# A change to a kernel

A Trainium2 kernel in raw Bass. Each change is traced through the code before it is run; then its result is given, and at the end why.

## The inputs

The reference program's inputs, by name, type and shape:

~~~text
L0_attn_hidden_states: float32 [16, 256, 128]
L0_attn_Wq: float32 [128, 128]
L0_attn_Wk: float32 [128, 128]
L0_attn_Wv: float32 [128, 128]
L0_attn_Wg: float32 [128, 128]
L0_attn_Wo: float32 [128, 128]
L0_attn_sk_w1: float32 [128, 16]
L0_attn_sk_w2: float32 [16, 256]
L0_attn_sk_b2: float32 [256]
L0_attn_sv_w1: float32 [128, 16]
L0_attn_sv_w2: float32 [16, 256]
L0_attn_sv_b2: float32 [256]
L0_attn_gnorm_w: float32 [32]
L0_ffn_router_ln_w: float32 [128]
L0_ffn_router_ln_b: float32 [128]
L0_ffn_router_w: float32 [128, 8]
L0_ffn_router_b: float32 [8]
L0_ffn_exp_ln_w: float32 [8, 128]
L0_ffn_exp_ln_b: float32 [8, 128]
L0_ffn_w1: float32 [8, 128, 512]
L0_ffn_b1: float32 [8, 512]
L0_ffn_w2: float32 [8, 512, 128]
L0_ffn_b2: float32 [8, 128]
L0_ffn_out_ln_w: float32 [128]
L0_ffn_out_ln_b: float32 [128]
L0_c: float32 [16, 128]
L0_wmod: float32 [128, 768]
~~~

## The kernel

This version passes the check below. Parts that the changes do not touch are left out, as marked.

~~~python
import numpy as np
from contextlib import ExitStack
import concourse.bass as bass
from concourse import mybir
F32 = mybir.dt.float32
BF16 = mybir.dt.bfloat16
U32 = mybir.dt.uint32
ACT = mybir.ActivationFunctionType
ALU = mybir.AluOpType
AX = mybir.AxisListType
P = 128
NB = 16
T = 256
D = 128
H = 4
HD = D // H
M = 64
# ... lines 18 to 33 left out
STEPS = 12
NS = -(-(NC2 + NE - 1) // STEPS) * STEPS
NROUND = NS // STEPS
GROUPS = [(b, b + 1) for b in range(0, NB - 2, 2)] + [(NB - 2,), (NB - 1,)]
def build(nc, inp, out):
    with ExitStack() as ctx:
        def sb(name, shape, dt=F32):
            return ctx.enter_context(nc.sbuf_tensor(name, shape, dt))
# ... lines 42 to 48 stand in the diff
        low1 = sb("low1", [P, 2 * LOW])
        low2 = sb("low2", [P, 4, P])
        cosT, sinT = sb("cosT", [P, T]), sb("sinT", [P, T])
        ident = sb("ident", [P, P])
        headmean = sb("headmean", [P, P])
# ... lines 54 to 84 left out
        ctx = ExitStack()
# ... lines 86 to 93 left out
        iota_j = sb("iota_j", [1, NS])
        mv1 = sb("mv1", [P, 2, 2]); st1 = sb("st1", [P, 2, 6]); ve1 = sb("ve1", [P, 2]); rs1 = sb("rs1", [P, 2])
        mv2 = sb("mv2", [P, 2, 2]); st2 = sb("st2", [P, 2, 6]); ve2 = sb("ve2", [P, 2]); rs2 = sb("rs2", [P, 2])
        mv3 = sb("mv3", [P, 2, 2]); st3 = sb("st3", [P, 2, 6]); ve3 = sb("ve3", [P, 2]); rs3 = sb("rs3", [P, 2])
# ... lines 98 to 106 stand in the diff
        g_sb, eg = sb("g_sb", [P, 2, T]), sb("eg", [P, 2, T])
        gate = sb("gate", [P, 4, T])
        wkT = sb("wkT", [P, 2, 2, T])
        wvT = sb("wvT", [P, 4, 2, T])
        z = sb("z", [P, 2, 4, T])
        r0 = sb("r0", [P, 4, T])
        rz = sb("rz", [P, 2, 4, T])
        wk_tok = sb("wk_tok", [P, 2, 2, H * M])
        S_sb = sb("S_sb", [P, 3, 512])
        A_sb = sb("A_sb", [P, 3, 512])
        eps_col = sb("eps_col", [P, 1])[:]
# ... lines 118 to 130 stand in the diff
            xhat_rdy ropemul_rdy lg2_rdy  lgsub_rdy t1_rdy on_rdy  rsum_rdy clip_rdy z_rdy
            set_route pad_fill pad_st endrow_rdy bt_rdy wb_st oh_rdy rank_mm slot_rdy xs_st tot_mm table_rdy
            rstd1_rdy gate_rdy wob_rdy rstd2_rdy s_masked rope_rdy rstd3_rdy a_masked egc_rdy pnorm_rdy dve_chain""".split()
        S = {n: sem(n) for n in names}
        def need(eng, name, batch):
            if isinstance(batch, int) and not 0 <= batch < NB:
                return
            eng.wait_ge(S[name], batch + 1)
        def need_apart(eng, name, batch):
            eng.wait_ge(S["vec_tp"], 1)
            need(eng, name, batch)
        def live(batch):
            return not isinstance(batch, int) or 0 <= batch < NB
# ... lines 144 to 146 left out
        def group_ending(batch):
            for g, group in enumerate(GROUPS):
# ... lines 149 to 151 left out
        SENT = {b: group[-1] + 5 + (n if group[-1] < NB - 3 else 0) for group in GROUPS for n, b in enumerate(group)}
        def columns(g):
            return 4 * len(GROUPS[g])
        def group_tiles(g):
            return slice(2 * GROUPS[g][0], 2 * GROUPS[g][-1] + 2)
# ... lines 157 to 165 left out
        block = ctx.enter_context(nc.Block())
        @block.sync
        def _(sp):
            xv = inp["x"].rearrange("b (c p) d -> p (b c) d", p=P)
            sp.dma_start(x_sb[:, 0:4, :], xv[:, 0:4, :]).then_inc(S["ld_x0"], 16)
            sp.wait_ge(S["ld_c"], 16)
            for dst, name in ((Wq, "Wq"), (Wk, "Wk")):
                sp.dma_start(dst[:], inp[name]).then_inc(S["ld_qk"], 16)
            for dst, name in ((Wqr, "Wq"), (Wkr, "Wk")):
                dv = dst[:].rearrange("p (h two c) -> p h two c", h=H, two=2)
                sv = inp[name].rearrange("p (h two c) -> p h two c", h=H, two=2)
                for half in range(2):
                    sp.dma_start(dv[:, :, half, :], sv[:, :, 1 - half, :]).then_inc(S["ld_qk"], 16)
            for dst, name in ((Wv, "Wv"), (Wg, "Wg"), (Wo, "Wo"), (cosT, "cosT"), (sinT, "sinT"), (routw, "router_w")):
                sp.dma_start(dst[:], inp[name]).then_inc(S["ld_w"], 16)
            sp.dma_start(low1[:, 0:LOW], inp["sk_w1"]).then_inc(S["ld_w"], 16)
            sp.dma_start(low1[:, LOW:2 * LOW], inp["sv_w1"]).then_inc(S["ld_w"], 16)
            sp.dma_start(rbias[:], inp["router_b"].partition_broadcast(P)).then_inc(S["ld_w"], 16)
            sp.dma_start(x_sb[:, 4:NT, :], xv[:, 4:NT, :]).then_inc(S["ld_x"], 16)
            sp.dma_start(bt_sb[:, :, B2 - FF:B2 - FF + D], inp["b2"].rearrange("e d -> (e d)").partition_broadcast(P).rearrange("p (e d) -> p e d", e=NE)).then_inc(S["ld_b2"], 16)
            sp.dma_start(w2s[:], inp["w2"].rearrange("e (c p) d -> p e c d", p=P)).then_inc(S["ld_ffn"], 16)
            sp.wait_ge(S["mod_rdy"], 2)
            sp.dma_start(mod_dram, mod_rows[:]).then_inc(S["mod_st"], 16)
            sp.wait_ge(S["mod_st"], 16)
            sp.wait_ge(S["ld_b2"], 16)
# ... lines 191 to 213 left out
        def _(pool):
            def gate_step(a, k):
                need(pool, "sig_rdy", a)
                nc.gpsimd.tensor_tensor(gate[:, k, :], g_sb[:, k % 2, :], eg[:, k % 2, :], ALU.mult).then_inc(S["gate_rdy"], 1)
# ... lines 218 to 234 stand in the diff
            nc.gpsimd.memset(ones_b[:], 1.0)
            nc.gpsimd.memset(keep[:], 1.0).then_inc(S["set_route"], 1)
            pool.wait_ge(S["set_route"], 1)
            nc.gpsimd.iota(padrow[:, :, D], pattern=[[2 * P, 2 * NE]], base=SPARE, channel_multiplier=2, **small)
            nc.gpsimd.memset(padrow[:, :, D + 1], -1.0)
            nc.gpsimd.affine_select(out=upper[:], in_=upper[:], compare_op=ALU.is_ge, fill=0.0, base=0,
                                    pattern=[[-1, P]], channel_multiplier=1)
            nc.gpsimd.memset(keep[:, :, 0], 0.0)
            nc.gpsimd.iota(iota_e[:], pattern=[[1, NE]], base=0, channel_multiplier=0, **small)
            nc.gpsimd.iota(bt_sb[:, :, EXPERT - FF], pattern=[[1, NE]], base=0, channel_multiplier=0, **small)
            nc.gpsimd.iota(iota_j[:], pattern=[[1, NS]], base=0, channel_multiplier=0, **small)
            nc.gpsimd.iota(ebase[:], pattern=[[REGION, NE]], base=1 - P, channel_multiplier=0, **small)
            nc.gpsimd.memset(onehot[:, 0, :, 0], 0.0)
            nc.gpsimd.iota(region_base[:], pattern=[[REGION // P, NE], [0, CMAX]], base=0, channel_multiplier=0, **small)
            nc.gpsimd.iota(xrow[:, :, D], pattern=[[2, NT]], base=0, channel_multiplier=NC2, **small).then_inc(S["set_route"], 1)
# ... lines 250 to 259 left out
            def iteration(i, k):
                a, b, c, e, d = i, i - 1, i - 2, i - 3, i - 4
                kb, kc, ke, kd = (k - 1) % 4, (k - 2) % 4, (k - 3) % 4, (k - 4) % 4
# ... lines 263 to 265 left out
                if live(b):
                    gate_step(b, kb)
                if live(c):
                    pool.wait_ge(S[f"modb_ld{kc}"], slot_loads(c, kc))
                    if isinstance(c, int) and c == 0:
                        pool.wait_ge(S["vec_rdy"], 2)
                    need(pool, "out_mm", c - 2)
# ... lines 273 to 282 stand in the diff
                    nc.gpsimd.tensor_tensor(rs2[:], ve2[:], halves[:], ALU.pow).then_inc(S["rstd2_rdy"], 1)
# ... lines 284 to 294 stand in the diff
                if live(e):
                    need(pool, "ve3_rdy", e)
# ... lines 297 to 306 stand in the diff
                        v = lgs[:, kb % 2, tile, :].rearrange("p (h m) -> p h m", h=H)
# ... lines 308 to 320 stand in the diff
        @block.scalar
        def _(act):
            act.wait_ge(S["set_zero"], 1)
            rows = ((R_C, NB, "c"), (R_LNW, NE, "exp_ln_w"), (R_LNB, NE, "exp_ln_b"), (R_B1, NE * NC, "b1"), (R_RW, 1, "router_ln_w"), (R_RB, 1, "router_ln_b"))
            for r, n, name in rows:
# ... lines 326 to 328 left out
                act.dma_start(vec_rows[r:r + n, :], src).then_inc(S["ld_c" if name == "c" else "ld_rows"], 16)
            act.dma_start(vec_rows[R_GN:R_GN + 1, :].rearrange("o (h c) -> o h c", h=H),
                          inp["gnorm_w"].unsqueeze(0).unsqueeze(1).broadcast_to([1, H, HD])).then_inc(S["ld_rows"], 16)
            act.dma_start(wmod[:], inp["wmod"]).then_inc(S["ld_wmod"], 16)
            nc.scalar.preload_act_table_set("natural_log_exp_and_others")
            act.wait_ge(S["vec_rdy"], 1)
            nc.scalar.activation(cT[:, 1, :], cT[:, 0, :], ACT.Exp, scale=-1.0).then_inc(S["silu_e"], 1)
            for n, w2, bias in ((0, "sk_w2", "sk_b2"), (1, "sv_w2", "sv_b2")):
                act.dma_start(low2[n * LOW:(n + 1) * LOW, 2 * n:2 * n + 2, :],
                              inp[w2].rearrange("r (a c) -> r a c", a=2)).then_inc(S["low2_ld"], 16)
                act.dma_start(low2[2 * LOW:2 * LOW + 1, 2 * n:2 * n + 2, :],
                              inp[bias].unsqueeze(0).rearrange("o (a c) -> o a c", a=2)).then_inc(S["low2_ld"], 16)
            def iteration(i, k):
                a, b, c, e, d = i, i - 1, i - 2, i - 3, i - 4
                kb, kc, kd = (k - 1) % 4, (k - 2) % 4, (k - 4) % 4
                if live(b):
                    need(act, "wkT_tp", b)
                    need(act, "lg_mm", b - 2)
                    nc.scalar.copy(wk_tok[:, kb % 2, :, :], b3[:].rearrange("p (c n) -> p c n", c=2)).then_inc(S["wk_tok_rdy"], 1)
                if live(e):
                    need(act, "ms_mm", e)
                    need(act, "t1_rdy", e - 1)
                    nc.scalar.activation(rs[:], b6[:, 0:T], ACT.Ln, bias=eps_col).then_inc(S["rsln_rdy"], 1)
                    need(act, "rsln_rdy", e)
                    nc.scalar.activation(rs[:], rs[:], ACT.Exp, scale=-0.5).then_inc(S["rs_rdy"], 1)
                if live(b):
                    need(act, "z_rdy", b)
                    need(act, "rz_rdy", b - 1)
                    nc.scalar.activation(r0[:], z[:, kb % 2, :, :], ACT.Ln).then_inc(S["lnz_rdy"], 1)
# ... lines 358 to 360 left out
                if live(a):
                    if isinstance(a, int) and a == 0:
                        act.wait_ge(S["mod_rdy"], 1)
                    need(act, "xT_tp", a)
                    need(act, "glt_mm", a - 2)
                    nc.scalar.activation(hT[:, k % 2, :], b3[:, 0:T], ACT.Identity, bias=saT[:, bass.ds(a, 1)],
                                         scale=caT[:, bass.ds(a, 1)]).then_inc(S["hT_rdy"], 1)
                if live(d):
# ... lines 369 to 380 stand in the diff
                    nc.scalar.copy(v_tok[:, k, :, :], b3[:, 0:T].rearrange("p (c n) -> p c n", c=2)).then_inc(S["v_rdy"], 1)
                if live(d):
                    need(act, "rlog_mm", d)
                    nc.scalar.copy(rlog[:, bass.ds(d * 2, 2), :], b3[:, T:T + 2 * NE].rearrange("p (c n) -> p c n", c=2)).then_inc(S["rlog_rdy"], 1)
                if live(a):
                    need(act, "glt_mm", a)
                    need(act, "skv_mm", a - 2)
                    nc.scalar.copy(lT[0:2 * LOW, k % 2, :], b3[0:2 * LOW, T:2 * T]).then_inc(S["lT_rdy"], 1)
                if live(a):
                    need(act, "gate_rdy", a - 2)
# ... lines 391 to 403 stand in the diff
                if live(a):
                    need(act, "skv_mm", a)
                    need(act, "a_mm", a - 4)
                    nc.scalar.activation(wkT[:, k % 2, :, :], b4[:].rearrange("p (c n) -> p c n", c=2), ACT.Exp).then_inc(S["wkexp_rdy"], 1)
                    nc.scalar.activation(wvT[:, k, :, :], b5[:].rearrange("p (c n) -> p c n", c=2), ACT.Exp).then_inc(S["wexp_rdy"], 1)
                if live(c):
                    need(act, "oT_mm", c)
                    need(act, "ms_mm", c - 1)
# ... lines 412 to 424 left out
        def _(dve):
# ... lines 426 to 432 left out
                ins.then_inc(S["dve_chain"], 1)
                return chain[0]
            link(nc.vector.memset(vec_rows[:], 0.0))
            nc.vector.memset(low2[:], 0.0).then_inc(S["set_zero"], 1)
# ... lines 437 to 444 stand in the diff
            link(nc.vector.tensor_copy(vecT[:, 0:NROW], b3[:, 0:NROW]))
            nc.vector.tensor_copy(cT[:, 0, :], vecT[:, R_C:R_C + NB]).then_inc(S["vec_rdy"], 1)
            dve.wait_ge(S["silu_e"], 1)
            link(nc.vector.tensor_scalar(cT[:, 1, :], cT[:, 1, :], 1.0, None, ALU.add))
            link(nc.vector.reciprocal(cT[:, 2, :], cT[:, 1, :]))
            nc.vector.tensor_tensor(cT[:, 3, :], cT[:, 0, :], cT[:, 2, :], ALU.mult).then_inc(S["silu_rdy"], 1)
            dve.wait_ge(S["mod_mm"], 1)
            nc.vector.tensor_copy(saT[:], b3[:, 0:NB])
            nc.vector.tensor_scalar(caT[:], b3[:, NB:2 * NB], 1.0, None, ALU.add).then_inc(S["mod_rdy"], 1)
            def modulation_rows():
                for n, m in ((0, GA), (1, GB)):
                    g = b7[0:NB, m * D:(m + 1) * D]
                    link(nc.vector.tensor_copy(mod_tmp[:, n, 0, :], g))
                    link(nc.vector.scalar_tensor_tensor(out=mod_tmp[:, n, 1, :], in0=mod_tmp[:, n, 0, :], scalar=-1.0,
                                                        in1=mod_tmp[:, n, 0, :], op0=ALU.mult, op1=ALU.max))
                    nc.vector.tensor_scalar(mod_tmp[:, n, 1, :], mod_tmp[:, n, 1, :], 0.25, None, ALU.max)
                    link(nc.vector.tensor_scalar(mod_tmp[:, n, 0, :], mod_tmp[:, n, 0, :], 0.0, 2.0, ALU.is_ge, ALU.mult))
                    nc.vector.scalar_tensor_tensor(out=mod_rows[:, m * D:(m + 1) * D], in0=mod_tmp[:, n, 0, :], scalar=-1.0,
                                                   in1=mod_tmp[:, n, 1, :], op0=ALU.add, op1=ALU.mult)
                nc.vector.tensor_copy(mod_rows[:, SB_ * D:(SB_ + 1) * D], b7[0:NB, SB_ * D:(SB_ + 1) * D])
                nc.vector.tensor_scalar(mod_rows[:, CB * D:(CB + 1) * D], b7[0:NB, CB * D:(CB + 1) * D], 1.0, None,
                                        ALU.add).then_inc(S["mod_rdy"], 1)
# ... lines 467 to 470 left out
            def ln_moments(st, mv, ve, n):
# ... lines 472 to 474 left out
                nc.vector.tensor_scalar(ve[:], mv[:, :, 1], EPS, None, ALU.add).then_inc(S[f"ve{n}_rdy"], 1)
# ... lines 476 to 479 left out
            def normalize(dst2, src2, mv, r):
                for tile in range(2):
                    last = nc.vector.tensor_scalar(dst2[tile], src2[tile], mv[:, tile, 0:1], r[:, tile:tile + 1],
                                                   ALU.subtract, ALU.mult)
# ... lines 484 to 486 left out
            def choose(g):
                tiles, n, buf, w = group_tiles(g), columns(g) // 2, g % 2, columns(g)
# ... lines 489 to 507 left out
                if w == CMAX:
                    scanned = [t[:].rearrange("p e c -> p (e c)") if t is keep else t[:, buf].rearrange("p e c -> p (e c)") for t in (seen, keep, onehot)]
                    nc.vector.tensor_tensor_scan(scanned[0], scanned[1], scanned[2], 0.0, ALU.mult, ALU.add).then_inc(S["oh_rdy"], 1)
# ... lines 511 to 517 left out
            def place(g):
                buf, w = g % 2, columns(g)
# ... lines 520 to 522 left out
                nc.vector.tensor_reduce(slot_f[:, 0:w], ranks[:, :, 0:w].rearrange("p e c -> p c e"), AX.X, ALU.add).then_inc(S["dve_chain"], 1)
# ... lines 524 to 526 left out
            def iteration(i, k):
                a, b, c, e = i, i - 1, i - 2, i - 3
                kb, kc, ke = (k - 1) % 4, (k - 2) % 4, (k - 3) % 4
                if live(a):
                    if isinstance(a, int) and a == 0:
                        dve.wait_ge(S["ld_x0"], 16)
                    if isinstance(a, int) and a == 2:
                        dve.wait_ge(S["ld_x"], 16)
                    sums1 = ln_sums([x_tile(a, 0), x_tile(a, 1)], st1)
                if live(b):
                    need(dve, "clip_rdy", b)
                    for j in range(4):
                        w = wkT[:, kb % 2, j, :] if j < 2 else wvT[:, kb, j - 2, :]
                        last = nc.vector.tensor_tensor_scan(z[:, kb % 2, j, :], ones[:], w, 0.0, ALU.mult, ALU.add)
# ... lines 541 to 546 left out
                if live(e):
                    need(dve, "rs_rdy", e)
                    nc.vector.tensor_tensor(onT1[:], b7[:, 0:T], rs[:], ALU.mult).then_inc(S["t1_rdy"], 1)
                if live(e):
                    need(dve, "t1_rdy", e)
                    need(dve, "gate_rdy", e)
                    nc.vector.tensor_tensor(onT[:, ke % 2, :], onT1[:], gate[:, ke, :], ALU.mult).then_inc(S["on_rdy"], 1)
                if live(a):
                    need(dve, "rstd1_rdy", a)
                    need(dve, "xT_tp", a - 2)
                    normalize([xn[:, k % 2, t, :] for t in range(2)], [x_tile(a, 0), x_tile(a, 1)], mv1, rs1).then_inc(S["xn_rdy"], 1)
                    if isinstance(a, int) and a == 0:
                        modulation_rows()
                        dve.wait_ge(S["ld_w"], 16 * N_W)
                        nc.vector.tensor_scalar(Wog[:], Wo[:], vecT[:, R_GN:R_GN + 1], None, ALU.mult)
                        nc.vector.tensor_scalar(routwg[:], routw[:], vecT[:, R_RW:R_RW + 1], None, ALU.mult).then_inc(S["vec_rdy"], 1)
                        dve.wait_ge(S["rb_mm"], 1)
                        nc.vector.tensor_tensor(rbias[:], b6[:, 0:NE], rbias[:], ALU.add).then_inc(S["rb_rdy"], 1)
# ... lines 565 to 568 left out
                if live(b):
                    need(dve, "r0_rdy", b)
                    last = nc.vector.tensor_tensor(z[:, kb % 2, :, :], z[:, kb % 2, :, :], r0[:], ALU.mult)
                    nu = mark(last)
                if live(e):
                    need(dve, "out_mm", e)
                    xe = x_sb[:, bass.ds(e * 2, 2), :]
                    nc.vector.tensor_tensor(xe, xe, b7[:, 0:T].rearrange("p (c n) -> p c n", c=2), ALU.add).then_inc(S["x1_rdy"], 1)
# ... lines 577 to 589 stand in the diff
                if live(a):
                    need(dve, "qk_mm", a)
                    need(dve, "rope_rdy", a - 2)
                    for n, bank in ((0, b4), (2, b5)):
                        nc.vector.tensor_tensor(rot[:, k % 2, n, :], bank[:, 0:T], cosT[:], ALU.mult)
                        last = nc.vector.tensor_tensor(rot[:, k % 2, n + 1, :], bank[:, T:2 * T], sinT[:], ALU.mult)
                    last.then_inc(S["ropemul_rdy"], 1)
                if live(b):
                    dve.wait_ge(S["dve_chain"], nu)
                    nc.vector.scalar_tensor_tensor(out=rz[:, kb % 2, :, :], in0=z[:, kb % 2, :, :], scalar=-2.0, in1=r0[:],
                                                   op0=ALU.add, op1=ALU.mult).then_inc(S["rz_rdy"], 1)
                if live(e):
# ... lines 602 to 605 left out
                    link(nc.vector.tensor_tensor(h2a[:], xn2[:], cb, ALU.mult))
                    nc.vector.tensor_tensor(h2[:], h2a[:], sbb, ALU.add).then_inc(S["h2_rdy"], 1)
                if live(b):
                    need(dve, "lg_mm", b)
                    need(dve, "lgtok_tp", b - 2)
                    need(dve, "rz_rdy", b)
                    nc.vector.scalar_tensor_tensor(out=lg2[:, kb % 2, :, :], in0=b7[:].rearrange("p (c n) -> p c n", c=2),
                                                   scalar=-float(HD) ** -0.5, in1=rz[:, kb % 2, 0:2, :],
                                                   op0=ALU.mult, op1=ALU.mult).then_inc(S["lg2_rdy"], 1)
                if live(e):
                    need_apart(dve, "h2_rdy", e)
                    ln_stats([h2[:, t, :] for t in range(2)], st3, mv3, ve3, 3)
                if live(b):
                    need(dve, "lgtok_tp", b)
                    need(dve, "pT_tp", b - 2)
                    lgv = b6[:].rearrange("p (g m) -> p g m", m=M)
                    link(nc.vector.tensor_reduce(mx[:].rearrange("p c h -> p (c h)"), lgv, AX.X, ALU.max))
                    nc.vector.tensor_tensor(lgs[:, kb % 2, :, :].rearrange("p c (h m) -> p (c h) m", h=H), lgv,
                                            mx[:].rearrange("p c h -> p (c h)").unsqueeze(2).broadcast_to([P, 2 * H, M]),
# ... lines 625 to 631 left out
                if live(b):
                    need(dve, "pexp_rdy", b)
                    need(dve, "pnorm_rdy", b - 1)
                    sums = mark(nc.vector.tensor_reduce(mx[:].rearrange("p c h -> p (c h)"),
                                                        lgs[:, kb % 2, :, :].rearrange("p c (h m) -> p (c h) m", h=H), AX.X, ALU.add))
                if live(a):
                    for w, exp_done, done in ((wkT[:, k % 2, :, :], "wkexp_rdy", "wkclip_rdy"), (wvT[:, k, :, :], "wexp_rdy", "clip_rdy")):
# ... lines 639 to 649 left out
            nc.vector.tensor_copy(endrow[:], b6[0:1, 0:NE]).then_inc(S["endrow_rdy"], 1)
            link(tt(count_i[:], b6[0:1, 0:NE], ebase[:], ALU.subtract))
            link(ts(count_i[:], count_i[:], 7, None, ALU.logical_shift_right))
            link(ts(ntile[:], count_i[:], 1.0, None, ALU.max))
            link(nc.vector.tensor_tensor_scan(tend[:], ones[0:1, 0:NE], ntile[:], 0.0, ALU.mult, ALU.add))
            link(ts(jump[:], ntile[:], -1.0, float(REGION // P), ALU.mult, ALU.add))
            link(tt(past[:], iota_j[:].unsqueeze(1).broadcast_to([1, NE, NS]), tend[:].unsqueeze(2).broadcast_to([1, NE, NS]), ALU.is_ge))
            link(nc.vector.tensor_reduce(exp_f[:], past[:].rearrange("p e s -> p s e"), AX.X, ALU.add))
            link(tt(past[:], past[:], jump[:].unsqueeze(2).broadcast_to([1, NE, NS]), ALU.mult))
            nc.vector.tensor_scalar(exp_i[:], exp_f[:], float(NE - 1), None, ALU.min)
            link(nc.vector.tensor_reduce(row_f[:], past[:].rearrange("p e s -> p s e"), AX.X, ALU.add))
            link(tt(row_f[:], row_f[:], iota_j[:], ALU.add))
            ts(row_i[:], row_f[:], float(P), None, ALU.mult).then_inc(S["table_rdy"], 1)
# ... lines 663 to 669 stand in the diff
            tp(b3[:, 0:P], vec_rows[:], ident[:]).then_inc(S["vec_tp"], 1)
            pe.wait_ge(S["silu_rdy"], 1)
            pe.wait_ge(S["ld_wmod"], 16)
            mm(b3[:, 0:NB], wmod[:, 0:D], cT[:, 3, :], start=True, stop=True)
            mm(b3[:, NB:2 * NB], wmod[:, D:2 * D], cT[:, 3, :], start=True, stop=True)
            mm(b7[0:NB, :], cT[:, 3, :], wmod[:, 2 * D:6 * D], start=True, stop=True).then_inc(S["mod_mm"], 1)
            pe.wait_ge(S["ld_qk"], 16 * N_QK)
            pe.wait_ge(S["set_dve"], 1)
            pe.wait_ge(S["mod_rdy"], 1)
            def rank(g):
                buf, w = g % 2, columns(g)
                o = b7[:, T:T + NE * w].rearrange("p (e c) -> p e c", e=NE)
                pe.wait_ge(S["oh_rdy"], g + 1)
                mm(o, ones_b[:], seen[:, buf, :, 1:1 + w], start=True, stop=False)
                mm(o, ones_b[:], region_base[:, :, 0:w], start=False, stop=False)
                mm(o, upper[:], onehot[:, buf, :, 1:1 + w], start=False, stop=True).then_inc(S["rank_mm"], 1)
            def iteration(i, k):
                a, b, c, e, d = i, i - 1, i - 2, i - 3, i - 4
                kb, kc, ke, kd = (k - 1) % 4, (k - 2) % 4, (k - 3) % 4, (k - 4) % 4
                if live(b):
                    need(pe, "wkclip_rdy", b)
                    need(pe, "eg_rdy", b)
                    for ch in range(2):
                        for pair in range(2):
                            last = tp(b3[:, ch * T + pair * P:ch * T + (pair + 1) * P],
                                      wkT[:, kb % 2, pair, ch * P:(ch + 1) * P], ident[:])
                    last.then_inc(S["wkT_tp"], 1)
# ... lines 697 to 702 left out
                if live(e):
                    need(pe, "sq_rdy", e)
                    need(pe, "lgsub_rdy", c)
                    need(pe, "px_rdy", e)
                    mm(b6[:, 0:T], headmean[:], sq[:], start=True, stop=True).then_inc(S["ms_mm"], 1)
# ... lines 708 to 718 stand in the diff
                    if isinstance(d, int):
                        need(pe, "rlog_rdy", d - 1)
                    for tile in range(2):
                        last = tp(b3[:, T + tile * P:T + (tile + 1) * P], xrow[:, 2 * d + tile, 0:D], ident[:])
                    last.then_inc(S["xhatT_tp"], 1)
                if live(a):
                    need(pe, "xn_rdy", a)
                    need(pe, "wk_tok_rdy", b)
                    for tile in range(2):
                        last = tp(b3[:, tile * P:(tile + 1) * P], xn[:, k % 2, tile, :], ident[:])
                    last.then_inc(S["xT_tp"], 1)
                if live(e):
                    need(pe, "on_rdy", e)
                    need(pe, "wob_rdy", e)
                    if group_ending(i - 5) is not None:
                        pe.wait_ge(S["slot_rdy"], group_ending(i - 5) + 1)
                    for tile in range(2):
                        last = mm(b7[:, tile * D:(tile + 1) * D], onT[:, ke % 2, tile * P:(tile + 1) * P], Wob[:, ke % 2, :],
                                  start=True, stop=True)
                    last.then_inc(S["out_mm"], 1)
                if live(c):
                    need(pe, "pnorm_rdy", c)
                    need(pe, "rsln_rdy", c - 1)
                    for pair in range(2):
                        for tile in range(2):
                            last = tp(b6[:, pair * T + tile * P:pair * T + (tile + 1) * P],
                                      lgs[:, kc % 2, tile, pair * P:(pair + 1) * P], ident[:])
                    last.then_inc(S["pT_tp"], 1)
                if live(a):
# ... lines 748 to 750 left out
                    for bank, w, wr in ((b4, Wq, Wqr), (b5, Wk, Wkr)):
                        mm(bank[:, 0:T], w[:], hh, start=True, stop=True)
                        last = mm(bank[:, T:2 * T], wr[:], hh, start=True, stop=True)
                    last.then_inc(S["qk_mm"], 1)
                if live(d):
                    need(pe, "xhatT_rdy", d)
                    for tile in range(2):
                        last = mm(b3[:, T + tile * NE:T + (tile + 1) * NE], xhatT[:, kd % 2, tile * P:(tile + 1) * P], routwg[:],
                                  start=True, stop=True)
                    last.then_inc(S["rlog_mm"], 1)
                if live(a):
                    if isinstance(a, int) and a == 0:
                        pe.wait_ge(S["ld_w"], 16 * N_W)
                        pe.wait_ge(S["low2_ld"], 64)
                        mm(b6[:, 0:NE], vecT[:, R_RB:R_RB + 1].broadcast_to([P, P]), routw[:], start=True, stop=True).then_inc(S["rb_mm"], 1)
                    need(pe, "xhatT_rdy", d)
                    for tile in range(2):
                        last = mm(b3[:, tile * D:(tile + 1) * D], hT[:, k % 2, tile * P:(tile + 1) * P], Wv[:], start=True, stop=True)
                    last.then_inc(S["v_mm"], 1)
                if live(b):
                    need(pe, "s_masked", b)
                    need(pe, "wk_tok_rdy", b)
                    need(pe, "x1_rdy", e)
                    for pair in range(2):
                        for ch in range(2):
                            for half in range(2):
# ... lines 777 to 784 stand in the diff
                    need(pe, "v_rdy", a)
                    need(pe, "rlog_rdy", d)
                    mm(b3[0:2 * LOW, T:2 * T], low1[:], hT[:, k % 2, :], start=True, stop=True)
                    mm(b3[:, 0:T], Wg[:], hT[:, k % 2, :], start=True, stop=True).then_inc(S["glt_mm"], 1)
# ... lines 789 to 801 stand in the diff
                    for tile in range(2):
                        for pair in range(2):
                            last = tp(b6[:, tile * T + pair * P:tile * T + (pair + 1) * P],
                                      lg2[:, kb % 2, pair, tile * P:(tile + 1) * P], ident[:])
                    last.then_inc(S["lgtok_tp"], 1)
                if live(a):
                    need(pe, "lT_rdy", a)
                    need(pe, "ropemul_rdy", a)
                    for n in range(4):
                        last = mm((b4, b5)[n // 2][:, (n % 2) * T:(n % 2 + 1) * T], low2[:, n, :], lT[:, k % 2, :], start=True, stop=True)
                    last.then_inc(S["skv_mm"], 1)
                if live(c):
                    need(pe, "a_masked", c)
                    need(pe, "lg2_rdy", b)
# ... lines 816 to 822 stand in the diff
                if isinstance(i, int):
                    if i == 0:
                        pe.wait_ge(S["mod_rdy"], 2)
            pipeline(pe, iteration)
            pe.wait_ge(S["slot_rdy"], len(GROUPS) - 1)
            rank(len(GROUPS) - 1)
            g = len(GROUPS) - 1
            mm(b6[:, 0:NE], ones_b[:], seen[:, g % 2, :, columns(g)], start=True, stop=False)
            mm(b6[:, 0:NE], ones_b[:], region_base[:, :, 0], start=False, stop=True).then_inc(S["tot_mm"], 1)
        ctx.close()
        ctx = outer
        LAG_T, LAG_U, LAG_D, LAG_S = 3, 4, 5, 7
# ... lines 835 to 918 left out
        def _(pool):
            nc.gpsimd.memset(halves4[:], -0.5).then_inc(S["f_halves"], 1)
            pool.wait_ge(S["f_halves"], 1)
            def step(n, k):
                kk = (k - LAG_S) % STEPS
                if has_tile(n, k - LAG_S):
                    need_tile(pool, "idxr_rdy", n, k - LAG_S)
                    need_tile(pool, "y_rdy", n, k - LAG_S)
                    nc.gpsimd.indirect_dma_start(y_dram, bass.IndirectOffsetOnAxis(idxr[:, kk % RING["scat"]:kk % RING["scat"] + 1], 0),
                                                 y[:, kk % RING["scat"], :], None).then_inc(S[f"scat{kk % RING['scat']}"], 16)
            for j in range(NS + LAG_S):
                step(j // STEPS, j % STEPS)
            for g in range(NG + 2):
# ... lines 932 to 936 left out
                if g >= 2:
# ... lines 938 to 940 left out
                    nc.gpsimd.tensor_tensor(xg_, xg_, yo[:, g % 2], ALU.add).then_inc(S["out_rdy"], 1)
        @block.scalar
        def _(act):
# ... lines 944 to 947 left out
            def step(n, k):
                if has_tile(n, k - LAG_U):
                    kk = (k - LAG_U) % STEPS
# ... lines 951 to 977 left out
        def _(dve):
# ... lines 979 to 990 left out
            dve.wait_ge(S["ld_ffn"], 16)
            dve.wait_ge(S["table_rdy"], 1)
            def step(n, k):
                if has_tile(n, k - LAG_T):
                    kk = (k - LAG_T) % STEPS
# ... lines 996 to 999 left out
                    nc.vector.scalar_tensor_tensor(out=idxr[:, s:s + 1], in0=xg[:, g, D + 1:D + 2], scalar=wbg[:, r, EXPERT:EXPERT + 1],
                                                   in1=xg[:, g, D:D + 1], op0=ALU.not_equal, op1=ALU.add).then_inc(S["idxr_rdy"], 1)
                    need_tile(dve, "up_mm", n, k - LAG_T - 2)
                    need_tile(dve, "tile_tp", n, k - LAG_T)
                    ts(xgT[:, kk % 2, :], tile_bank[kk % 2][:, 0:P], wbg[:, r, LNW:LNW + 1], wbg[:, r, LNB:LNB + 1], ALU.mult, ALU.add).then_inc(S["xgT_rdy"], 1)
                    e = dve.value_load(at(exp_i, n, k - LAG_T), min_val=0, max_val=NE - 1)
                    need_tile(dve, "down_mm", n, k - LAG_T - 2)
                    nc.vector.tensor_copy(w2c[:, kk % 2], w2s[:, bass.ds(e, 1), :, :].squeeze(1)).then_inc(S["w2c_rdy"], 1)
                if has_tile(n, k - LAG_D):
                    kk = (k - LAG_D) % STEPS
                    need_ring(dve, "scat", n, k - LAG_D - RING["scat"])
                    need_tile(dve, "down_mm", n, k - LAG_D)
                    tt(y[:, kk % RING["scat"], :], down_bank[kk % 2][:, 0:D], wbg[:, kk % RING["wb"], B2:B2 + D], ALU.add).then_inc(S["y_rdy"], 1)
            def output_factors(n, b0, w):
                gv = gbb[:, bass.ds(b0, w), :]
                tt(outw[:, bass.ds(b0, w), :], gv, olw[:].unsqueeze(1).broadcast_to([P, w, D]), ALU.mult)
                tt(gv, gv, olb[:].unsqueeze(1).broadcast_to([P, w, D]), ALU.mult).then_inc(S["outb_rdy"], 1)
                dve.wait_ge(S["outb_rdy"], n)
                xv = x_sb[:, bass.ds(b0 * 2, 2 * w), :].rearrange("p (b c) d -> p b c d", c=2)
                tt(xv, xv, gv.unsqueeze(2).broadcast_to([P, w, 2, D]), ALU.add).then_inc(S["f_fin"], 1)
# ... lines 1020 to 1026 left out
            for g in range(NG + 1):
# ... lines 1028 to 1035 left out
                if g >= 1:
                    dve.wait_ge(S["rs4_rdy"], g)
                    nc.vector.scalar_tensor_tensor(out=nmr[:, (g - 1) % 2, :], in0=mv4[:, (g - 1) % 2, :, 0], scalar=-1.0, in1=rs4[:, (g - 1) % 2, :],
                                                   op0=ALU.mult, op1=ALU.mult).then_inc(S["nmr_rdy"], 1)
# ... lines 1040 to 1044 left out
                if g < NG:
# ... lines 1046 to 1050 left out
                    ts(ve4[:], mv4[:, g % 2, :, 1], EPS, None, ALU.add).then_inc(S["ve4_rdy"], 1)
                if g >= 1:
# ... lines 1053 to 1057 left out
                    tt(v(yo[:, (g - 1) % 2]), v(yn[:]), outw[:, b0:b0 + GROUP // 2, :].unsqueeze(2).broadcast_to([P, GROUP // 2, 2, D]), ALU.mult).then_inc(S["yo_rdy"], 1)
        @block.tensor
        def _(pe):
            mm = nc.tensor.matmul
            def step(n, k):
                if has_tile(n, k - LAG_T):
                    kk = k - LAG_T
                    need_tile(pe, "xgT_rdy", n, kk - 2)
                    need_ring(pe, "gath", n, kk)
                    nc.tensor.transpose(tile_bank[kk % 2][:, 0:P], xg[:, kk % RING["gath"], 0:D], ident[:]).then_inc(S["tile_tp"], 1)
                if has_tile(n, k - LAG_U):
                    kk = k - LAG_U
# ... lines 1070 to 1075 left out
                if has_tile(n, k - LAG_D):
                    kk = k - LAG_D
# ... lines 1078 to 1090 left out
def rope_tables():
    half = HD // 2
# ... lines 1093 to 1108 left out
~~~

## The check

Each version is built for the chip and then run in the instruction-level simulator with its race detector on. The run must end, and the outputs must be finite and agree with the reference within bounds. A version can fail by a data race, a semaphore race, a deadlock, NaN or inf, wrong values, a read of memory that it has not written, or a refusal by the build. The simulator fills memory that was never written with NaN and refuses most reads of bytes that still belong to an earlier tile.

## Change 1, to the kernel above

~~~diff
--- before.py
+++ after.py
@@ -42,7 +42,8 @@
         outer = ctx
         def sem(name):
             return outer.enter_context(nc.semaphore(name))
-        banks = [ctx.enter_context(nc.psum_tensor(f"bank{i}", [P, 512], F32)) for i in range(8)]
+        sa_ps = ctx.enter_context(nc.psum_tensor("sa_ps", [P, 3, 512], F32))
+        banks = [sa_ps[:, i, :] for i in range(3)] + [ctx.enter_context(nc.psum_tensor(f"bank{i}", [P, 512], F32))[:] for i in range(3, 8)]
         b3, b4, b5, b6, b7 = banks[3:]
         x_sb = sb("x_sb", [P, NT, D])
         Wq, Wqr, Wk, Wkr, Wv, Wg, Wo, Wog = [sb(n, [P, D]) for n in ("Wq", "Wqr", "Wk", "Wkr", "Wv", "Wg", "Wo", "Wog")]
@@ -98,9 +99,7 @@
         xn = sb("xn", [P, 2, 2, D])
         hT = sb("hT", [P, 2, T])
         rot = sb("rot", [P, 2, 4, T])
-        Qx = sb("Qx", [P, 2, H, T])
-        qT = sb("qT", [P, T])
-        headmask = sb("headmask", [P, H, 2])
+        qT = sb("qT", [P, 2, T])
         kT = sb("kT", [P, 2, T])
         lT = sb("lT", [P, 2, T])
         v_tok = sb("v_tok", [P, 4, 2, D])
@@ -118,13 +117,13 @@
         lg2 = sb("lg2", [P, 2, 2, T])
         mx = sb("mx", [P, 2, H]); rsum = sb("rsum", [P, 2, H])
         lgs = sb("lgs", [P, 2, 2, H * M])
-        Px = sb("Px", [P, 2, H, T])
+        Px = sb("Px", [P, 2, 2, T])
         sq = sb("sq", [P, T]); rs = sb("rs", [P, T]); onT1 = sb("onT1", [P, T]); onT = sb("onT", [P, 2, T])
         Wob = sb("Wob", [P, 2, D])
         xn2 = sb("xn2", [P, 2, D]); h2 = sb("h2", [P, 2, D]); h2a = sb("h2a", [P, 2, D])
         xhatT = sb("xhatT", [P, 2, T])
-        names = """ld_x0 ld_x ld_qk ld_w ld_c ld_wmod ld_rows ld_ffn ld_b2 set_pool set_dve set_zero low2_ld vec_tp vec_rdy silu_e silu_rdy mod_mm mod_rdy mod_st q_rdy modb_ld0 modb_ld1 modb_ld2 modb_ld3
-            wkT_tp out_mm pT_tp s_mm s_mm01 a_mm01 wkexp_rdy wkclip_rdy s_copied01 a_copied01 xT_tp xhatT_tp qk_mm v_mm rlog_mm lg_mm a_mm glt_mm lgtok_tp oT_mm skv_mm ms_mm
+        names = """ld_x0 ld_x ld_qk ld_w ld_c ld_wmod ld_rows ld_ffn ld_b2 set_pool set_dve set_zero low2_ld vec_tp vec_rdy silu_e silu_rdy mod_mm mod_rdy mod_st modb_ld0 modb_ld1 modb_ld2 modb_ld3
+            wkT_tp out_mm pT_tp s_mm s_mm012 a_mm012 wkexp_rdy wkclip_rdy xT_tp xhatT_tp qk_mm v_mm rlog_mm lg_mm a_mm glt_mm lgtok_tp oT_mm skv_mm ms_mm
             lnz_rdy r0_rdy wk_tok_rdy s_copied hT_rdy xhatT_rdy v_rdy rlog_rdy a_copied lT_rdy eg_rdy sq_rdy wexp_rdy pexp_rdy
             rb_mm rb_rdy  rsln_rdy rs_rdy sigln_rdy sig_rdy
               ve1_rdy xn_rdy px_rdy  rz_rdy x1_rdy   ve2_rdy   h2_rdy   ve3_rdy
@@ -218,17 +217,15 @@
             nc.gpsimd.memset(ident[:], 1.0).then_inc(S["set_pool"], 1)
             nc.gpsimd.memset(headmean[:], 1.0 / HD).then_inc(S["set_pool"], 1)
             nc.gpsimd.memset(halves[:], -0.5).then_inc(S["set_pool"], 1)
-            nc.gpsimd.memset(headmask[:], 1.0).then_inc(S["set_pool"], 1)
-            pool.wait_ge(S["set_pool"], 4)
+            pool.wait_ge(S["set_pool"], 3)
             nc.gpsimd.affine_select(out=ident[:], in_=ident[:], compare_op=ALU.is_equal, fill=0.0, base=0,
                                     pattern=[[-1, P]], channel_multiplier=1).then_inc(S["set_pool"], 1)
-            for n, hm in enumerate((headmean[:].rearrange("p (h c) -> p h c", h=H), headmask[:])):
-                w = hm.shape[2]
-                nc.gpsimd.affine_select(out=hm, in_=hm, compare_op=ALU.is_ge, fill=0.0, base=0,
-                                        pattern=[[-HD, H], [0, w]], channel_multiplier=1).then_inc(S["set_pool"], 1)
-                pool.wait_ge(S["set_pool"], 6 + 2 * n)
-                nc.gpsimd.affine_select(out=hm, in_=hm, compare_op=ALU.is_ge, fill=0.0, base=HD - 1,
-                                        pattern=[[HD, H], [0, w]], channel_multiplier=-1).then_inc(S["set_pool"], 1)
+            hm = headmean[:].rearrange("p (h c) -> p h c", h=H)
+            nc.gpsimd.affine_select(out=hm, in_=hm, compare_op=ALU.is_ge, fill=0.0, base=0,
+                                    pattern=[[-HD, H], [0, HD]], channel_multiplier=1).then_inc(S["set_pool"], 1)
+            pool.wait_ge(S["set_pool"], 5)
+            nc.gpsimd.affine_select(out=hm, in_=hm, compare_op=ALU.is_ge, fill=0.0, base=HD - 1,
+                                    pattern=[[HD, H], [0, HD]], channel_multiplier=-1).then_inc(S["set_pool"], 1)
             small = dict(allow_small_or_imprecise_dtypes=True)
             nc.gpsimd.memset(padrow[:], 0.0)
             nc.gpsimd.memset(upper[:], -1.0)
@@ -273,10 +270,8 @@
                     nc.gpsimd.tensor_tensor(Wob[:, kc % 2, :], Wog[:], modb[:, kc, GA * D:(GA + 1) * D],
                                             ALU.mult).then_inc(S["wob_rdy"], 1)
                 if live(b):
-                    need_apart(pool, "s_copied01", b)
-                    causal01(S_sb)
-                    need_apart(pool, "s_copied", b)
-                    causal2(S_sb, "s_masked")
+                    need(pool, "s_copied", b)
+                    causal(S_sb, "s_masked")
                 scatter_some(i, 0)
                 if live(e):
                     need(pool, "ve2_rdy", e)
@@ -284,11 +279,7 @@
                 if live(a):
                     need(pool, "ropemul_rdy", a)
                     need(pool, "s_mm", a - 2)
-                    nc.gpsimd.tensor_tensor(qT[:], rot[:, k % 2, 0, :], rot[:, k % 2, 1, :], ALU.add).then_inc(S["q_rdy"], 1)
-                if live(a):
-                    need_apart(pool, "q_rdy", a)
-                    for h in range(H):
-                        nc.gpsimd.tensor_scalar(Qx[:, k % 2, h, :], qT[:], headmask[:, h, 0:1], 1.0, ALU.mult, ALU.mult)
+                    nc.gpsimd.tensor_tensor(qT[:, k % 2, :], rot[:, k % 2, 0, :], rot[:, k % 2, 1, :], ALU.add)
                     nc.gpsimd.tensor_tensor(kT[:, k % 2, :], rot[:, k % 2, 2, :], rot[:, k % 2, 3, :],
                                             ALU.add).then_inc(S["rope_rdy"], 1)
                 scatter_some(i, 1)
@@ -297,10 +288,8 @@
                     nc.gpsimd.tensor_tensor(rs3[:], ve3[:], halves[:], ALU.pow).then_inc(S["rstd3_rdy"], 1)
                 scatter_some(i, 2)
                 if live(c):
-                    need_apart(pool, "a_copied01", c)
-                    causal01(A_sb)
-                    need_apart(pool, "a_copied", c)
-                    causal2(A_sb, "a_masked")
+                    need(pool, "a_copied", c)
+                    causal(A_sb, "a_masked")
                 if live(b):
                     need(pool, "rsum_rdy", b)
                     for tile in range(2):
@@ -308,13 +297,12 @@
                         last = nc.gpsimd.tensor_tensor(v, v, rsum[:, tile, :].unsqueeze(2).broadcast_to([P, H, M]), ALU.mult)
                     last.then_inc(S["pnorm_rdy"], 1)
                 scatter_some(i, 3)
-            def causal01(buf):
-                d = buf[:, 0:2, :].rearrange("p two (h t) -> p (two h) t", h=2)[:, :, 0:P]
-                nc.gpsimd.affine_select(out=d, in_=d, compare_op=ALU.is_ge, fill=0.0, base=0, pattern=[[0, H], [1, P]], channel_multiplier=-1)
-            def causal2(buf, name):
-                d = buf[:, 2, :].rearrange("p (h t) -> p h t", h=H)
-                nc.gpsimd.affine_select(out=d, in_=d, compare_op=ALU.is_ge, fill=0.0, base=0, pattern=[[0, H], [1, P]],
-                                        channel_multiplier=-1).then_inc(S[name], 1)
+            def causal(buf, name):
+                d = buf[:].rearrange("p n (b t) -> p n b t", t=P)
+                for blocks in (d[:, :, 0:3:2, :], d[:, 0:2, 3, :]):
+                    last = nc.gpsimd.affine_select(out=blocks, in_=blocks, compare_op=ALU.is_ge, fill=0.0, base=0,
+                                                   pattern=[[0, n] for n in blocks.shape[1:-1]] + [[1, P]], channel_multiplier=-1)
+                last.then_inc(S[name], 1)
             pipeline(pool, iteration)
             for column in range(4):
                 scatter(NB - 1, column)
@@ -369,12 +357,8 @@
                     need(act, "xhatT_tp", d)
                     nc.scalar.copy(xhatT[:, kd % 2, :], b3[:, T:2 * T]).then_inc(S["xhatT_rdy"], 1)
                 if live(b):
-                    need(act, "s_mm01", b)
-                    for n in range(2):
-                        last = nc.scalar.copy(S_sb[:, n, :], banks[n][:])
-                    last.then_inc(S["s_copied01"], 1)
                     need(act, "s_mm", b)
-                    nc.scalar.copy(S_sb[:, 2, :], banks[2][:]).then_inc(S["s_copied"], 1)
+                    nc.scalar.copy(S_sb[:], sa_ps[:]).then_inc(S["s_copied"], 1)
                 if live(a):
                     need(act, "v_mm", a)
                     need(act, "oT_mm", a - 4)
@@ -391,13 +375,9 @@
                     nc.scalar.copy(g_sb[:, k % 2, :], b3[:, 0:T])
                     nc.scalar.activation(eg[:, k % 2, :], b3[:, 0:T], ACT.Exp, scale=-1.0).then_inc(S["eg_rdy"], 1)
                 if live(c):
-                    need(act, "a_mm01", c)
+                    need(act, "a_mm", c)
                     need(act, "oT_mm", c - 2)
-                    for n in range(2):
-                        last = nc.scalar.copy(A_sb[:, n, :], banks[n][:])
-                    last.then_inc(S["a_copied01"], 1)
-                    need(act, "a_mm", c)
-                    nc.scalar.copy(A_sb[:, 2, :], banks[2][:]).then_inc(S["a_copied"], 1)
+                    nc.scalar.copy(A_sb[:], sa_ps[:]).then_inc(S["a_copied"], 1)
                 if live(b):
                     need(act, "lgsub_rdy", b)
                     nc.scalar.activation(lgs[:, kb % 2, :, :], lgs[:, kb % 2, :, :], ACT.Exp).then_inc(S["pexp_rdy"], 1)
@@ -437,8 +417,6 @@
             nc.vector.memset(ones[:], 1.0)
             nc.vector.memset(sq[:], 1.0)
             nc.vector.memset(eps_col, EPS)
-            nc.vector.memset(Qx[:], 0.0)
-            nc.vector.memset(Px[:], 0.0)
             link(nc.vector.memset(lT[:], 0.0))
             nc.vector.memset(lT[2 * LOW:2 * LOW + 1, :, :], 1.0).then_inc(S["set_dve"], 1)
             dve.wait_ge(S["vec_tp"], 1)
@@ -577,13 +555,8 @@
                 if live(c):
                     need(dve, "pT_tp", c)
                     need(dve, "a_mm", c - 2)
-                    for pair in range(2):
-                        for half in range(2):
-                            q = slice(half * M, (half + 1) * M)
-                            last = nc.vector.scalar_tensor_tensor(
-                                out=Px[q, kc % 2, 2 * pair + half, :], in0=b6[q, pair * T:(pair + 1) * T], scalar=-1.0,
-                                in1=rz[q, kc % 2, 2 + pair, :], op0=ALU.mult, op1=ALU.mult)
-                    last.then_inc(S["px_rdy"], 1)
+                    nc.vector.scalar_tensor_tensor(out=Px[:, kc % 2, :, :], in0=b6[:].rearrange("p (c n) -> p c n", c=2), scalar=-1.0,
+                                                   in1=rz[:, kc % 2, 2:4, :], op0=ALU.mult, op1=ALU.mult).then_inc(S["px_rdy"], 1)
                 if live(e):
                     need_apart(dve, "x1_rdy", e)
                     ln_stats([x_tile(e, 0), x_tile(e, 1)], st2, mv2, ve2, 2)
@@ -663,7 +636,30 @@
         @block.tensor
         def _(pe):
             mm, tp = nc.tensor.matmul, nc.tensor.transpose
-            pe.wait_ge(S["set_pool"], 9)
+            def causal_blocks(product):
+                for s, t, cols in ((0, slice(0, T), slice(0, T)), (1, slice(P, T), slice(T, T + P))):
+                    for h in range(3):
+                        last = product(h, s, t, sa_ps[:, h, cols])
+                return last
+            def causal_rest(product):
+                for n, s, t in ((0, 0, slice(0, P)), (2, 0, slice(P, T)), (1, 1, slice(P, T))):
+                    last = product(3, s, t, sa_ps[:, n, T + P:2 * T])
+                return last
+            def scores(k):
+                def product(h, s, t, o):
+                    d = slice(h * HD, (h + 1) * HD)
+                    return mm(o, kT[d, k % 2, s * P:(s + 1) * P], qT[d, k % 2, t], start=True, stop=True)
+                return product
+            def reads(k):
+                def product(h, s, t, o):
+                    m = slice((h % 2) * M, (h % 2 + 1) * M)
+                    return mm(o, wvT[m, k, h // 2, s * P:(s + 1) * P], Px[m, k % 2, h // 2, t], start=True, stop=True)
+                return product
+            def causal_part(buf, h, ch):
+                if h < 3:
+                    return buf[:, h, 0:T] if ch == 0 else buf[:, h, T:T + P]
+                return buf[:, 0:3:2, T + P:2 * T] if ch == 0 else buf[:, 1, T + P:2 * T]
+            pe.wait_ge(S["set_pool"], 6)
             pe.wait_ge(S["set_route"], 2)
             pe.wait_ge(S["ld_c"], 16)
             pe.wait_ge(S["ld_rows"], 16 * 6)
@@ -708,11 +704,7 @@
                 if live(b):
                     need(pe, "rope_rdy", b)
                     need(pe, "a_copied", b - 2)
-                    kk = kT[:, kb % 2, :]
-                    for n in range(2):
-                        last = mm(banks[n][:], kk[:, 0:P], Qx[:, kb % 2, 2 * n:2 * n + 2, :], start=True, stop=True)
-                    last.then_inc(S["s_mm01"], 1)
-                    mm(banks[2][:], kk[:, P:T], Qx[:, kb % 2, :, P:T], start=True, stop=True).then_inc(S["s_mm"], 1)
+                    causal_blocks(scores(kb)).then_inc(S["s_mm012"], 1)
                 if live(d):
                     need(pe, "xhat_rdy", d)
                     need(pe, "wk_tok_rdy", b)
@@ -727,6 +719,9 @@
                     for tile in range(2):
                         last = tp(b3[:, tile * P:(tile + 1) * P], xn[:, k % 2, tile, :], ident[:])
                     last.then_inc(S["xT_tp"], 1)
+                if live(b):
+                    need(pe, "s_mm012", b)
+                    causal_rest(scores(kb)).then_inc(S["s_mm"], 1)
                 if live(e):
                     need(pe, "on_rdy", e)
                     need(pe, "wob_rdy", e)
@@ -777,8 +772,7 @@
                                 h = 2 * pair + half
                                 w = wk_tok[:, kb % 2, ch, h * M:(h + 1) * M]
                                 o = b7[half * M:(half + 1) * M, pair * T + ch * P:(pair + 1) * T]
-                                r = S_sb[:, pair, half * T:(half + 1) * T] if ch == 0 else \
-                                    S_sb[:, 2, h * P:(h + 1) * P]
+                                r = causal_part(S_sb, h, ch)
                                 last = mm(o, w, r, start=ch == 0, stop=ch == 1)
                     last.then_inc(S["lg_mm"], 1)
                 if live(a):
@@ -789,13 +783,7 @@
                 if live(c):
                     need(pe, "px_rdy", c)
                     need(pe, "s_copied", b)
-                    for pair in range(2):
-                        last = mm(banks[pair][:], wvT[:, kc, pair, 0:P], Px[:, kc % 2, 2 * pair:2 * pair + 2, :], start=True, stop=True)
-                    last.then_inc(S["a_mm01"], 1)
-                    for pair in range(2):
-                        last = mm(banks[2][:, pair * T:(pair + 1) * T], wvT[:, kc, pair, P:T],
-                                  Px[:, kc % 2, 2 * pair:2 * pair + 2, P:T], start=True, stop=True)
-                    last.then_inc(S["a_mm"], 1)
+                    causal_blocks(reads(kc)).then_inc(S["a_mm012"], 1)
                 if live(b):
                     need(pe, "lg2_rdy", b)
                     need(pe, "px_rdy", c)
@@ -804,6 +792,9 @@
                             last = tp(b6[:, tile * T + pair * P:tile * T + (pair + 1) * P],
                                       lg2[:, kb % 2, pair, tile * P:(tile + 1) * P], ident[:])
                     last.then_inc(S["lgtok_tp"], 1)
+                if live(c):
+                    need(pe, "a_mm012", c)
+                    causal_rest(reads(kc)).then_inc(S["a_mm"], 1)
                 if live(a):
                     need(pe, "lT_rdy", a)
                     need(pe, "ropemul_rdy", a)
@@ -816,7 +807,7 @@
                     need(pe, "x1_rdy", e)
                     for ch in range(2):
                         for h in range(H):
-                            r = A_sb[:, h // 2, (h % 2) * T:(h % 2 + 1) * T] if ch == 0 else A_sb[:, 2, h * P:(h + 1) * P]
+                            r = causal_part(A_sb, h, ch)
                             last = mm(b7[h * HD:(h + 1) * HD, ch * P:T], v_tok[:, kc, ch, h * HD:(h + 1) * HD], r,
                                       start=ch == 0, stop=ch == 1)
                     last.then_inc(S["oT_mm"], 1)
~~~

### Trace

1. The hunks in order.
- Banks 0 to 2 become one PSUM tensor `sa_ps` [P, 3, 512].
- `Qx` and `headmask` go; `qT` becomes [P, 2, T]; `Px` becomes [P, 2, 2, T].
- Semaphores `q_rdy`, `s_mm01`, `a_mm01`, `s_copied01`, `a_copied01` go; `s_mm012`, `a_mm012` come.
- Pool setup: new `set_pool` counts, `headmean` only.
- Pool: one `causal` call each for `S_sb` and `A_sb`; `qT` is written with no increment of its own; `causal` issues two `affine_select`.
- ScalarE: one three-bank copy each into `S_sb` and `A_sb`.
- VectorE: two memsets go; `Px` is written by one instruction.
- TensorE: new helpers, `set_pool` wait 6, `causal_blocks` and `causal_rest` for scores and reads, `causal_part` as moving operand of `lg_mm` and `oT_mm`.

2. Does `set_pool` add up? Three memsets give 3 and `wait_ge(S["set_pool"], 3)` passes. The `ident` select gives 4, the first `hm` select 5, `wait_ge(..., 5)` needs both, and the second `hm` select gives 6. TensorE waits for 6, the full count.

3. Does the layout cover `sa_ps` and match its readers? With T = 256, `causal_blocks` writes bank h (0 to 2): columns 0:256 hold head h, s = 0, t 0:256; columns 256:384 hold s = 1, t 128:256. `causal_rest` writes columns 384:512: bank 0 gets (s0, t 0:128), bank 2 gets (s0, t 128:256), bank 1 gets (s1, t 128:256). All 1536 columns are written before the copy.
In blocks of 128, the diagonal ones are blocks 0 and 2 of every bank, plus block 3 of banks 0 and 1. `d[:, :, 0:3:2, :]` and `d[:, 0:2, 3, :]` select exactly those. Block 3 of bank 2 stays unmasked, as an off-diagonal block must.
`causal_part(buf, 3, 0)` is `buf[:, 0:3:2, 384:512]`, t 0:256 in order; `ch == 1` takes bank 1. The values line up.

4. Is `Px` fully written without its memset? The new instruction writes all 128 partitions of `Px[:, kc % 2, :, :]` from `b6` and `rz[:, kc % 2, 2:4, :]`, with one PSUM input. `reads` takes rows `m` of pair `h // 2`, where the old loop placed head `2 * pair + half`. `need(dve, "a_mm", c - 2)` still guards the slot, and `a_mm` now fires after the last read in `causal_rest`. `qT[:, k % 2, :]` is likewise written whole before use.

5. Row tiles in one bank. The Trainium skill page "PSUM — Partial Sum Buffer" states that two TensorE writes from different row tiles may not access one bank together.
Scores: head h starts at partition 32h and writes bank h only inside `causal_blocks`. Head 3 (partition 96) writes banks 0, 2, 1 only after `need(pe, "s_mm012", b)`.
Reads: heads 0 and 2 use rows 0:64 (banks 0 and 2), head 1 rows 64:128 (bank 1). Head 3 waits on `a_mm012`.
The increment sits on the last matmul, and the Trainium skill page "TensorE: Matmul & The Clock Gate" states that matmuls complete in program order. The two waits close the conflict. Start partitions 0, 32, 64 and 96 are legal for the 32-row slices, shared by `kT` and `qT`, and 0 and 64 for the 64-row slices, shared by `wvT` and `Px`.

6. Written-bits. Every new matmul has `start=True, stop=True`, so a later start clears bits only and the data of the earlier columns stays. None of these matmuls accumulates in `sa_ps`.

7. Are `sa_ps` writes and copies ordered? Trip i = 1: b = 0, scores need `a_copied` -2 (skipped); the copy needs `s_mm` ≥ 1. Trip i = 2: b = 1, c = 0; scores need `a_copied` -1, skipped. The earlier copy of batch 0 is covered by `lg_mm` of trip 1, which waits on `s_masked` 0, itself behind `s_copied` 0. Reads then need `s_copied` ≥ 2. Trip i = 8: scores of b = 7 need `a_copied` batch 5, the reads of trip 7; reads of c = 6 need `s_copied` batch 7. Trip i = 17: c = 15, b = 16, `need` returns; `s_copied` batch 15 was awaited in trip 16. The banks are ordered on every trip.

8. Deadlock from the split? `causal_rest(scores)` follows `xT_tp`, which needs `xn_rdy` a and `wk_tok_rdy` b; both producers stand ahead of any wait on `s_mm` in their streams. ScalarE's copy then unblocks `v_rdy`, needed later on TensorE. `causal_rest(reads)` follows `lgtok_tp`, which needs `lg2_rdy` b and `px_rdy` c. `lg2_rdy` needs `lg_mm` b, issued earlier; neither depends on `a_mm` c. No cycle forms.

9. Overwrite of `S_sb` and `A_sb`. The copy into `S_sb` for b needs `s_mm` b, which completes after `lg_mm` b - 1 in matmul order, and that waited on `s_masked` b - 1. The copy into `A_sb` for c needs `a_mm` c, which follows `oT_mm` c - 1, behind `a_masked` c - 1. Both chains end in semaphores.

10. GpSimd increments carried by a neighbour. `s_masked` is raised by the second select only, and `rope_rdy` by the `kT` add only. The Trainium skill page "GPSIMD Engine Reference" states that each core serves its own 16 partitions, starts the next instruction after finishing its share, and that completion needs all eight cores; it warns only about reads across cores. Both pairs work partition by partition, so the second completion covers the first. The two selects write disjoint blocks, so no wait is needed between them. The write of `qT` is behind `need(pool, "s_mm", a - 2)`, which now covers head 3.

11. Removed waits. `need_apart` also carried `wait_ge(S["vec_tp"], 1)`, long met once `s_copied` has risen. `q_rdy` guarded only the `Qx` writes. The pool lines left out between `live(b)` blocks are not printed, so whether a wait directly precedes `need(pool, "s_copied", b)` there is seen only in part: the printed neighbours are the `Wob` product and the `rs3` power, with `scatter_some` between in one case. The removed memsets leave `link(memset(lT))` and `set_dve` intact.

12. Operand legality. The ScalarE copy reads 1536 fp32 elements across three banks, under ScalarE's PSUM limit of 4K free elements, and multi-bank reads are allowed on trn2. Each matmul output is at most 256 columns inside one bank. The first select has three free dims [3, 2, 128] with pattern `[[0, 3], [0, 2], [1, P]]`. SBUF use falls; PSUM still totals eight banks.

13. Weighing. No step reached a fault. The riskiest new access is head 3 writing columns 384:512 of banks that other row tiles have just written, closed by `need(pe, "s_mm012", b)` and `need(pe, "a_mm012", c)`. The remaining doubt lies in the new operand forms at build. The forecast is a pass.

Verdict before the run: it passes the check (chance of passing: 80 in 100).

### Result

The version passed the check. It also gave the right result on a Trainium2 chip.

## Why change 1 passed

A near version failed with a data race:

~~~text
PsumBankConflict: PSUM bank conflict (core 0): PE WRITE(sa_ps) and the earlier PE WRITE(sa_ps) both use PSUM bank 0, partitions 0-31, and nothing orders them: the earlier instruction is PE instruction #27 and engine PE is only synchronized with PE instructions through #19. PSUM collision: two Tensor Engine matmuls from different row tiles (stationary operands at SBUF partitions 0 and 96, tiling mode 32x128) write the same PSUM bank quadrant (partitions 0-127 and 0-127) without ordering. The PE array runs different row tiles of one tiling mode concurrently; on trn2 this is NRT error 1004 (PSUM_COLLISION) at 4 or more fp32 columns per matmul and silently wrong sums at 1-2 columns.
[cut]
~~~

From that version to this one:

~~~diff
--- before.py
+++ after.py
@@ -124,5 +124,5 @@
         xhatT = sb("xhatT", [P, 2, T])
         names = """ld_x0 ld_x ld_qk ld_w ld_c ld_wmod ld_rows ld_ffn ld_b2 set_pool set_dve set_zero low2_ld vec_tp vec_rdy silu_e silu_rdy mod_mm mod_rdy mod_st modb_ld0 modb_ld1 modb_ld2 modb_ld3
-            wkT_tp out_mm pT_tp s_mm wkexp_rdy wkclip_rdy xT_tp xhatT_tp qk_mm v_mm rlog_mm lg_mm a_mm glt_mm lgtok_tp oT_mm skv_mm ms_mm
+            wkT_tp out_mm pT_tp s_mm s_mm012 a_mm012 wkexp_rdy wkclip_rdy xT_tp xhatT_tp qk_mm v_mm rlog_mm lg_mm a_mm glt_mm lgtok_tp oT_mm skv_mm ms_mm
             lnz_rdy r0_rdy wk_tok_rdy s_copied hT_rdy xhatT_rdy v_rdy rlog_rdy a_copied lT_rdy eg_rdy sq_rdy wexp_rdy pexp_rdy
             rb_mm rb_rdy  rsln_rdy rs_rdy sigln_rdy sig_rdy
@@ -638,9 +638,22 @@
             mm, tp = nc.tensor.matmul, nc.tensor.transpose
             def causal_blocks(product):
-                for s, cols in ((0, slice(0, T)), (1, slice(T, T + P))):
+                for s, t, cols in ((0, slice(0, T), slice(0, T)), (1, slice(P, T), slice(T, T + P))):
                     for h in range(3):
-                        product(h, s, s, sa_ps[:, h, cols])
-                product(3, 0, 0, sa_ps[:, 0:3:2, T + P:2 * T])
-                return product(3, 1, 1, sa_ps[:, 1, T + P:2 * T])
+                        last = product(h, s, t, sa_ps[:, h, cols])
+                return last
+            def causal_rest(product):
+                for n, s, t in ((0, 0, slice(0, P)), (2, 0, slice(P, T)), (1, 1, slice(P, T))):
+                    last = product(3, s, t, sa_ps[:, n, T + P:2 * T])
+                return last
+            def scores(k):
+                def product(h, s, t, o):
+                    d = slice(h * HD, (h + 1) * HD)
+                    return mm(o, kT[d, k % 2, s * P:(s + 1) * P], qT[d, k % 2, t], start=True, stop=True)
+                return product
+            def reads(k):
+                def product(h, s, t, o):
+                    m = slice((h % 2) * M, (h % 2 + 1) * M)
+                    return mm(o, wvT[m, k, h // 2, s * P:(s + 1) * P], Px[m, k % 2, h // 2, t], start=True, stop=True)
+                return product
             def causal_part(buf, h, ch):
                 if h < 3:
@@ -692,9 +705,5 @@
                     need(pe, "rope_rdy", b)
                     need(pe, "a_copied", b - 2)
-                    kk, qq = kT[:, kb % 2, :], qT[:, kb % 2, :]
-                    def scores(h, s, t, out):
-                        d = slice(h * HD, (h + 1) * HD)
-                        return mm(out, kk[d, s * P:(s + 1) * P], qq[d, t * P:T], start=True, stop=True)
-                    causal_blocks(scores).then_inc(S["s_mm"], 1)
+                    causal_blocks(scores(kb)).then_inc(S["s_mm012"], 1)
                 if live(d):
                     need(pe, "xhat_rdy", d)
@@ -711,4 +720,7 @@
                         last = tp(b3[:, tile * P:(tile + 1) * P], xn[:, k % 2, tile, :], ident[:])
                     last.then_inc(S["xT_tp"], 1)
+                if live(b):
+                    need(pe, "s_mm012", b)
+                    causal_rest(scores(kb)).then_inc(S["s_mm"], 1)
                 if live(e):
                     need(pe, "on_rdy", e)
@@ -772,8 +784,5 @@
                     need(pe, "px_rdy", c)
                     need(pe, "s_copied", b)
-                    def reads(h, s, t, out):
-                        m = slice((h % 2) * M, (h % 2 + 1) * M)
-                        return mm(out, wvT[m, kc, h // 2, s * P:(s + 1) * P], Px[m, kc % 2, h // 2, t * P:T], start=True, stop=True)
-                    causal_blocks(reads).then_inc(S["a_mm"], 1)
+                    causal_blocks(reads(kc)).then_inc(S["a_mm012"], 1)
                 if live(b):
                     need(pe, "lg2_rdy", b)
@@ -784,4 +793,7 @@
                                       lg2[:, kb % 2, pair, tile * P:(tile + 1) * P], ident[:])
                     last.then_inc(S["lgtok_tp"], 1)
+                if live(c):
+                    need(pe, "a_mm012", c)
+                    causal_rest(reads(kc)).then_inc(S["a_mm"], 1)
                 if live(a):
                     need(pe, "lT_rdy", a)
~~~

The tightest place is columns 384:512 of `sa_ps`. In `scores`, `d = slice(h * HD, (h + 1) * HD)` puts head 0's stationary operand at partition 0 and head 3's at partition 96, and both write bank 0 on all 128 partitions.

The deciding rule comes from the Trainium skill page "PSUM — Partial Sum Buffer", and the message repeats it: two TensorE writes from different row tiles of one tiling mode may not use one bank quadrant unordered. Disjoint columns and queue order do not help.

The near version issued `product(3, 0, 0, sa_ps[:, 0:3:2, T + P:2 * T])` directly after the loop over heads 0 to 2. The message names bank 0, "partitions 0 and 96, tiling mode 32x128", instruction #27 unordered and sync only through #19. The pair is a head 0 score matmul and that head 3 matmul: only the score matmuls have 32-row operands, heads 0 and 3 start at those partitions, and both write bank 0.

This version moves head 3 into `causal_rest`, behind `need(pe, "s_mm012", b)`. It also splits the matmul that wrote banks 0 and 2 into one per bank, which by itself adds no order. The increment sits on the last matmul of `causal_blocks`, and matmuls complete in program order. `need(pe, "a_mm012", c)` does the same for `reads`, where head 3 (rows 64:128) writes banks 0 and 2 after heads 0 and 2 (rows 0:64); a version lacking only that wait is not run.

The trace in hindsight. Step 5 decided it: it mapped heads to row tiles and banks and closed the conflict with the `s_mm012` and `a_mm012` waits, the lines the near version lacked.

Step 11 is right that the `vec_tp` wait is long met: TensorE issues the transpose that raises `vec_tp` in its setup, ahead of every score matmul, and `s_copied` follows `s_mm`. It is false only where it says that pool lines between the `live(b)` blocks are not printed: the listing and the diff together print all of them, and no wait stands between the `Wob` product and `need(pool, "s_copied", b)`. Step 8 rested in part on left-out ScalarE and VectorE lines.

The pass settles the build doubts of steps 12 and 13: the three-bank copy, the strided select and the strided moving operand were accepted, and the chip run gave the right result.

To carry over. When a change replaces masked full-height matmuls by per-head partition slices, list for each PSUM bank the start partitions of the stationary operands that write it. Wherever two of one tiling mode that write the same bank quadrant differ, look for an explicit drain or a TensorE wait from which the completion of the earlier matmuls follows, even when the columns are disjoint.
